# A change to a kernel

A Trainium2 kernel in raw Bass. Each change is traced through the code before it is run; then its result is given, and at the end why.

## The inputs

From the reference program:

~~~python
kernel_name = 'mk_flamingo_gated_d1_seqx_r8_4c4abb'
~~~

The reference program's inputs, by name, type and shape:

~~~text
x: float32 [16, 128, 256]
ctx_2048: float32 [16, 128, 256]
g_xattn: float32 [1]
g_ffn: float32 [1]
L0_xattn_gamma: float32 []
L0_ffn_ln1_w: float32 [256]
L0_ffn_ln2_w: float32 [256]
L0_ffn_wq: float32 [256, 2048]
L0_ffn_wk: float32 [256, 512]
L0_ffn_wv: float32 [256, 512]
L0_ffn_wo: float32 [2048, 256]
L0_ffn_gate_w: float32 [32, 256]
L0_ffn_bias_e: float32 [32]
L0_ffn_weg: float32 [32, 256, 128]
L0_ffn_weu: float32 [32, 256, 128]
L0_ffn_wed: float32 [32, 128, 256]
L0_ffn_wsg: float32 [256, 128]
L0_ffn_wsu: float32 [256, 128]
L0_ffn_wsd: float32 [128, 256]
~~~

## The kernel

This version passes the check below. Parts that the changes do not touch are left out, as marked.

~~~python
from contextlib import ExitStack
import numpy as np
import concourse.bass as bass
from concourse import mybir
F32 = mybir.dt.float32
BF16 = mybir.dt.bfloat16
I32 = mybir.dt.int32
U32 = mybir.dt.uint32
ALU = mybir.AluOpType
ACT = mybir.ActivationFunctionType
AX = mybir.AxisListType
P = 128
# ... lines 13 to 18 stand in the diff
E, TOPK, I = 32, 4, 128
EPS_LN, EPS_RMS, NORM_MIN = 1e-5, 1e-6, 1e-12
THETA = 10000.0
MASKED = -1e30
T = NB * S
REGION = T + P
SHARED_ROW = E * REGION
X_ROWS = SHARED_ROW + T
ROUTED_TILES = (T * TOPK - E) // P + E + 1
TILES = NB + ROUTED_TILES
# ... lines 29 to 35 stand in the diff
NCONST = _at
def constant_table():
    t = np.zeros((P, NCONST), np.float32)
    def put(name, value):
        a, b = COLS[name]
        t[:, a:b] = value
    p = np.arange(P)
    put("ident", np.eye(P))
    put("before", p[:, None] < p[None, :])
    put("causal", np.where(p[None, :] <= p[:, None], 0.0, MASKED))
    inv = (1.0 / THETA ** (np.arange(0, D, 2, dtype=np.float32) / np.float32(D))).astype(np.float32)
    ang = np.arange(S, dtype=np.float32)[:, None] * inv[None, :]
    cos = np.repeat(np.cos(ang), 2, axis=1)
    sin = np.repeat(np.sin(ang), 2, axis=1)
    sin[:, 0::2] *= -1
    scale = 1.0 / np.sqrt(np.float32(D))
    put("q_cos", cos * scale)
# ... lines 53 to 63 stand in the diff
    put("region", np.arange(E)[None, :] * REGION)
# ... lines 65 to 76 stand in the diff
        def bank(name, n=1):
            return stack.enter_context(nc.psum_tensor(name, [P, n, 512], F32))
        def sem(name):
            return stack.enter_context(nc.semaphore(name))
        tab = sb("tab", [P, NCONST])
        col = {k: tab[:, a:b] for k, (a, b) in COLS.items()}
        ident = col["ident"]
        before16 = sb("before16", [P, P], BF16)
        causal16 = sb("causal16", [P, P], BF16)
        ident16 = sb("ident16", [P, P], BF16)
        ones16 = sb("ones16", [P, P], BF16)
        gates = sb("gates", [P, 3])
        tanhs = sb("tanhs", [P, 2])
        tgx = sb("tgx", [P, 1])
        lnw = sb("lnw", [P, 2, KT])
        bias_sb = sb("bias_sb", [P, E])
        x1 = sb("x1", [P, NB, H])
        stats = sb("stats", [P, 6])
        mv1 = sb("mv1", [P, 2])
        mv = sb("mv", [P, NB, 2])
        arg = sb("arg", [P, 2, NB])
        inv = sb("inv", [P, 2, NB])
        wq_sb = sb("wq_sb", [P, KT, HQ * D])
        wk_sb = sb("wk_sb", [P, KT, HKV * D])
# ... lines 101 to 193 stand in the diff
            def residual(dve, b):
                dve.wait_ge(xs["ret"], b + 1)
                nc.vector.scalar_tensor_tensor(ret2[:], ret[:], tgx[:], x1[:, b, :], ALU.mult, ALU.add
                                               ).then_inc(xs["x1"], 1)
                dve.wait_ge(xs["x1"], b + 1)
                nc.vector.bn_stats(stats[:], ret2[:]).then_inc(xs["st2"], 1)
                dve.wait_ge(xs["st2"], b + 1)
                nc.vector.tensor_scalar(x1[:, b, :], ret2[:], 1.0, None, ALU.mult)
                nc.vector.bn_aggr(mv1[:], stats[:]).then_inc(xs["agg2"], 1)
                dve.wait_ge(xs["agg2"], b + 1)
# ... lines 204 to 396 stand in the diff
        oh_all = sb("oh_all", [P, NB, TOPK, E])
        slots_all = sb("slots_all", [P, NB, TOPK])
        rw_all = sb("rw_all", [P, NB, TOPK])
        counts = sb("counts", [P, E])
        counts16 = sb("counts16", [P, E], BF16)
        tick_v = sb("tick_v", [P, 2])
        tick_p = sb("tick_p", [P, 3])
        wsem = sem("moe_weights")
        wsem2 = sem("moe_weights2")
        s_sh = [sem(f"shared_rows{i}") for i in range(2)]
        s_sc = [sem(f"scattered{i}") for i in range(2)]
        def hold_v():
            nc.vector.tensor_copy(tick_v[:, 0:1], tick_v[:, 1:2])
        def hold_p(u=0):
            return nc.gpsimd.tensor_tensor(tick_p[:, u:u + 1], tick_p[:, 2:3], tick_p[:, 2:3], ALU.add)
        def load_expert_weights(sp, lo, hi, done):
            sp.dma_start(gu[:, lo:hi, :, 0:I], weg[lo:hi].rearrange("e (t p) i -> p (e t) i", p=P)).then_inc(done, 16)
            sp.dma_start(gu[:, lo:hi, :, I:2 * I], weu[lo:hi].rearrange("e (t p) i -> p (e t) i", p=P)).then_inc(done, 16)
        EARLY = E // 2
        with ExitStack() as pf:
            def fsb(name, shape, dt=F32):
                return pf.enter_context(nc.sbuf_tensor(name, shape, dt))
# ... lines 419 to 422 left out
            v_sb = fsb("v_sb", [P, 2, HKV * D])
# ... lines 424 to 432 left out
            negmax = fsb("fnegmax", [P, 2, GQ])
# ... lines 434 to 455 left out
            wsum = fsb("wsum", [P, 1])
            wmax = fsb("wmax", [P, 1])
            wrec = fsb("wrec", [P, 1])
            fs = {n: sem("f_" + n) for n in (
                "wo", "init", "pool_init", "zr", "htp", "ht", "proj", "cs", "rope", "v", "tp", "qk", "s", "max", "exp", "rinv",
                "norm", "ptp", "pt", "otp", "ot", "y", "resid", "rstd", "xn", "rtp", "rt", "logit", "rmax", "rexp",
                "route", "prefix", "slot", "mix", "weights")}
# ... lines 463 to 470 stand in the diff
                sp.dma_start(gu[:, E, :, 0:I], wsg.rearrange("(t p) i -> p t i", p=P)).then_inc(wsem, 16)
                sp.dma_start(gu[:, E, :, I:2 * I], wsu.rearrange("(t p) i -> p t i", p=P)).then_inc(wsem, 16)
                sp.dma_start(dn[:, E], wsd).then_inc(wsem, 16)
                load_expert_weights(sp, 0, EARLY, wsem)
                sp.dma_start(dn[:, 0:E], wed.rearrange("e i h -> i e h")).then_inc(wsem, 16)
            def pe_head_transpose(pe, b):
                pe.wait_ge(fs["zr"], b + 1)
                if later(b):
                    pe.wait_ge(fs["qk"], 5 * b)
                for t in range(KT):
                    last = nc.tensor.transpose(tp_b[:, t * P:(t + 1) * P], zr[:, t * P:(t + 1) * P], ident)
                last.then_inc(fs["htp"], 1)
            def pe_project(pe, b, c):
                if c == 0:
                    pe.wait_ge(fs["ht"], 2 * b + 2)
                if c == 0 and later(b):
                    pe.wait_ge(fs["cs"], 10 * b - 2)
                if c == 1 and later(b):
# ... lines 489 to 496 left out
                at = max(c - 2, 0) * GQ * D
                for t in range(KT):
                    last = nc.tensor.matmul(pj_b[c % 2], h_t[:, t], w[:, t, at:at + GQ * D], start=(t == 0), stop=(t == KT - 1))
# ... lines 500 to 509 left out
            def pe_scores(pe, b, u, g):
                if g == 0:
                    pe.wait_ge(fs["qk"], 5 * b + 5)
                if g >= 2:
                    pe.wait_ge(fs["exp"], 16 * b + 4 * (g - 1))
                elif later(b):
                    pe.wait_ge(fs["exp"], 16 * b - 8 + 4 * (g + 1))
# ... lines 517 to 561 left out
            def act_copy_scaled(dst, src, w, done):
                for t in range(KT):
                    nc.scalar.activation(dst[:, t], src[:, t * P:(t + 1) * P], ACT.Copy, scale=lnw[:, w, t:t + 1]
                                         ).then_inc(done, 1)
# ... lines 566 to 586 left out
            def act_exp(act, b, g):
# ... lines 588 to 592 left out
                for j in range(GQ):
                    nc.scalar.activation(pr[:, g % 2, j], s_b[g % 2][:, j * S:(j + 1) * S], ACT.Exp,
                                         bias=negmax[:, g % 2, j:j + 1], accum_out=sums[:, g % 2, j:j + 1]
                                         ).then_inc(fs["exp"], 1)
# ... lines 597 to 615 left out
            def dve_rotate(dve, b, r):
                c = 0 if r == 0 else r + 1
                bank = pj_b[c % 2]
# ... lines 619 to 622 left out
                nc.vector.tensor_tensor(r_cos[:].rearrange("p (h d) -> p h d", h=GQ), bank.rearrange("p (h d) -> p h d", h=GQ),
                                        col[cs].unsqueeze(1).to_broadcast([P, GQ, D]), ALU.mult).then_inc(fs["cs"], 1)
                pairs = "p (h d two) -> p h d two"
                nc.vector.tensor_tensor(
                    r_sin[:].rearrange(pairs, h=GQ, two=2), bank.rearrange(pairs, h=GQ, two=2)[:, :, :, ::-1],
                    col[sn].rearrange("p (d two) -> p d two", two=2).unsqueeze(1).to_broadcast([P, GQ, D // 2, 2]),
                    ALU.mult).then_inc(fs["cs"], 1)
            def dve_max(dve, b, g):
                dve.wait_ge(fs["s"], 4 * b + g + 1)
                nc.vector.tensor_reduce(negmax[:, g % 2], s_b[g % 2].rearrange("p (h s) -> p h s", h=GQ), AX.X, ALU.max,
                                        negate=True).then_inc(fs["max"], 1)
            def dve_normalize(dve, b, g):
                dve.wait_ge(fs["exp"], 16 * b + 4 * g + 4)
# ... lines 636 to 643 left out
            def dve_residual(dve, b):
# ... lines 645 to 649 left out
                nc.vector.tensor_tensor(r2[:], m_b[:, 0:H], z[:], ALU.add).then_inc(fs["resid"], 1)
                dve.wait_ge(fs["resid"], R + 2)
                nc.vector.bn_stats(stats[:], r2[:]).then_inc(fs["resid"], 1)
# ... lines 653 to 655 left out
                nc.vector.bn_aggr(mv1[:], stats[:]).then_inc(fs["resid"], 1)
# ... lines 657 to 660 left out
                nc.vector.tensor_tensor(rms_arg[:, 1:2], rms_arg[:, 0:1], mv1[:, 1:2], ALU.add).then_inc(fs["resid"], 1)
            def dve_rms(dve, b, u):
# ... lines 663 to 666 left out
                nc.vector.tensor_scalar(xn[:, u], r2[:], rms_inv[:], None, ALU.mult).then_inc(fs["xn"], 1)
            def dve_router_max(dve, b):
                dve.wait_ge(fs["logit"], b + 1)
                nc.vector.tensor_reduce(rneg[:], m_b[:, 0:E], AX.X, ALU.max, negate=True).then_inc(fs["rmax"], 1)
            def dve_choose(dve, b):
                R = 8 * b
                done = fs["route"]
                dve.wait_ge(fs["rexp"], b + 1)
                nc.vector.reciprocal(rrec[:], rsum[:]).then_inc(done, 1)
                dve.wait_ge(done, R + 1)
                nc.vector.tensor_scalar(both[:, 1], rexp[:], rrec[:], None, ALU.mult).then_inc(done, 1)
                dve.wait_ge(done, R + 2)
                nc.vector.tensor_tensor(biased[:], both[:, 1], bias_sb[:], ALU.add).then_inc(done, 1)
                dve.wait_ge(done, R + 3)
                hold_v()
                nc.vector.max(top8[:], biased[:]).then_inc(done, 1)
                dve.wait_ge(done, R + 4)
                hold_v()
                nc.vector.max_index(idx8[:], top8[:], biased[:]).then_inc(done, 1)
                dve.wait_ge(done, R + 5)
                nc.vector.tensor_copy(idxf[:], idx8[:, 0:TOPK]).then_inc(done, 1)
                dve.wait_ge(done, R + 6)
                nc.vector.tensor_tensor(oh[:], col["iota_e"].unsqueeze(1).to_broadcast([P, TOPK, E]),
                                        idxf[:].unsqueeze(2).to_broadcast([P, TOPK, E]), ALU.is_equal).then_inc(done, 1)
                dve.wait_ge(done, R + 7)
                with nc.allow_low_precision(reason="a sum of ones and zeros that is one or zero"):
                    nc.vector.tensor_reduce(mask16[:], oh[:].rearrange("p k e -> p e k"), AX.X, ALU.add
                                            ).then_inc(done, 1)
# ... lines 695 to 729 left out
                nc.gpsimd.tensor_tensor(rms_inv[:], rms_arg[:, 1:2], col["power"][:, 0:1], ALU.pow).then_inc(fs["rstd"], 1)
# ... lines 731 to 744 left out
                def body(b, u, prep=True, route=True):
                    pe_scores(pe, b, u, 0)
                    if prep:
                        pe_head_transpose(pe, b + 1)
                    pe_scores(pe, b, u, 1)
                    if prep:
                        pe_project(pe, b + 1, 0)
                        pe_project(pe, b + 1, 1)
                    pe_probs_transpose(pe, b, 0)
                    if route:
                        pe_router_transpose(pe, b - 1, 1 - u)
                    if prep:
                        pe_project(pe, b + 1, 2)
                    pe_weigh(pe, b, u, 0)
                    pe_scores(pe, b, u, 2)
                    if prep:
                        pe_chunk_transpose(pe, b + 1, 0)
                    pe_probs_transpose(pe, b, 1)
                    if route:
                        pe_logits(pe, b - 1)
                    if prep:
                        pe_project(pe, b + 1, 3)
                    pe_weigh(pe, b, u, 1)
                    pe_scores(pe, b, u, 3)
                    if prep:
                        pe_chunk_transpose(pe, b + 1, 1)
                    pe_probs_transpose(pe, b, 2)
                    if prep:
                        pe_project(pe, b + 1, 4)
                    pe_weigh(pe, b, u, 2)
                    if prep:
                        pe_chunk_transpose(pe, b + 1, 2)
                        pe_project(pe, b + 1, 5)
                    pe_probs_transpose(pe, b, 3)
                    if route:
                        pe_prefix(pe, b - 1)
                    if prep:
                        pe_chunk_transpose(pe, b + 1, 3)
                    pe_out(pe, b, 0, HQ - GQ)
                    pe_weigh(pe, b, u, 3)
                    if prep:
                        pe_chunk_transpose(pe, b + 1, 4)
                    pe_out(pe, b, HQ - GQ, HQ)
# ... lines 788 to 806 left out
                def body(b, u, prep=True, route=True):
                    act_exp(act, b, 0)
                    if prep:
                        act_head_transpose(act, b + 1)
                    act_exp(act, b, 1)
                    if prep:
                        act_values(act, b + 1, 1 - u)
                    act_probs(act, b, 0)
                    if route:
                        act_router_transpose(act, b - 1)
                        act_shared_rows(act, b - 1, 1 - u)
                    act_weighed(act, b, 0)
                    act_exp(act, b, 2)
                    if prep:
                        act_chunk(act, b + 1, 1 - u, 0)
                    act_probs(act, b, 1)
                    if route:
                        act_route(act, b - 1)
                    act_weighed(act, b, 1)
                    act_exp(act, b, 3)
                    if prep:
                        act_chunk(act, b + 1, 1 - u, 1)
                    act_probs(act, b, 2)
                    act_weighed(act, b, 2)
                    if prep:
                        act_chunk(act, b + 1, 1 - u, 2)
                    act_probs(act, b, 3)
                    if prep:
                        act_chunk(act, b + 1, 1 - u, 3)
                    act_weighed(act, b, 3)
                    if prep:
                        act_chunk(act, b + 1, 1 - u, 4)
# ... lines 839 to 855 left out
                def body(b, u, prep=True, route=True):
                    if prep:
                        dve_norm_rows(dve, b + 1)
                    dve_max(dve, b, 0)
                    if route:
                        dve_residual(dve, b - 1)
                    dve_max(dve, b, 1)
                    dve_normalize(dve, b, 0)
                    if route:
                        dve_rms(dve, b - 1, 1 - u)
                    if prep:
                        dve_rotate(dve, b + 1, 0)
                    dve_normalize(dve, b, 1)
                    if prep:
                        dve_rotate(dve, b + 1, 1)
                    dve_max(dve, b, 2)
                    if route:
                        dve_router_max(dve, b - 1)
                    if prep:
                        dve_rotate(dve, b + 1, 2)
                    dve_normalize(dve, b, 2)
                    dve_max(dve, b, 3)
                    if route:
                        dve_choose(dve, b - 1)
                    if prep:
                        dve_rotate(dve, b + 1, 3)
                    dve_normalize(dve, b, 3)
                    if route:
                        dve_slots(dve, b - 1, 1 - u)
                    if prep:
                        dve_rotate(dve, b + 1, 4)
# ... lines 887 to 907 left out
                def body(b, u, prep=True, route=True):
                    if route:
                        pool_rms(pool, b - 1)
                    if prep:
                        for r in range(5):
                            pool_rotate(pool, b + 1, r)
                    if route:
                        pool_scatter(pool, b - 1, 1 - u)
# ... lines 916 to 963 left out
        with nc.Block() as block:
# ... lines 965 to 1021 left out
            def _(pe):
                nc.tensor.matmul(cnt_b[:, 0:E], ones16[:], counts16[:], start=True, stop=True).then_inc(bs["count"], 1)
# ... lines 1024 to 1031 left out
                def expert_of(s):
                    at = tile_tab[0:1, 0, bass.ds(s, 1)] if in_loop(s) else tile_tab[0:1, 0, s:s + 1]
# ... lines 1034 to 1077 left out
            def _(act):
                def step(s, j):
# ... lines 1080 to 1090 left out
                    if in_loop(s) or 3 <= s:
# ... lines 1092 to 1096 left out
                        at = y_tiles[s - 3]
# ... lines 1098 to 1244 left out
~~~

## The check

Each version is built for the chip and then run in the instruction-level simulator with its race detector on. The run must end, and the outputs must be finite and agree with the reference within bounds. A version can fail by a data race, a semaphore race, a deadlock, NaN or inf, wrong values, a read of memory that it has not written, or a refusal by the build. The simulator fills memory that was never written with NaN and refuses most reads of bytes that still belong to an earlier tile. The race detector takes semaphore waits and drains, with what follows from them, as order. Queue order serves between TensorE's matmuls and transposes, except in the row-tile case below; on another engine it does not order a compute instruction's write after an earlier compute instruction's read, whatever the distance. It also counts as data races, when nothing orders them, two engines on one PSUM bank and 32-partition quadrant, reads included; two matmuls from different row tiles of one tiling mode into one bank and quadrant; and two Pool instructions in which different Q7 cores both read or both write the same 16 partitions, the cores being counted from each operand's start partition. A wait on an engine's compute instruction covers its earlier compute instructions. Most reads of SBUF or PSUM bytes last written under another tensor's name are refused, padding included.

## Change 1, to the kernel above

~~~diff
--- before.py
+++ after.py
@@ -13,6 +13,8 @@
 NB, S, H = 16, 128, 256
 KT = H // P
 XH, XD, XL = 8, 16, 256
+QB = NB // 4
+RING = 4
 NPAR = 2
 HQ, HKV, D = 16, 4, 128
 GQ = HQ // HKV
@@ -29,7 +31,7 @@
 Y_ROWS = TILES * P
 COLS, _at = {}, 0
 for _name, _n in (("ident", P), ("before", P), ("causal", P), ("q_cos", D), ("q_sin", D), ("k_cos", D),
-                  ("k_sin", D), ("parity", 2), ("unit_row", 2), ("keep_row", 2), ("ones_mask", NPAR * 32),
+                  ("k_sin", D), ("head_row", XH), ("ones_mask", NPAR * 32),
                   ("iota_e", E), ("region", E), ("power", 2 * NB), ("tile_no", 1)):
     COLS[_name] = (_at, _at + _n)
     _at += _n
@@ -53,11 +55,7 @@
     put("q_sin", sin * scale)
     put("k_cos", cos)
     put("k_sin", sin)
-    odd = (p // XD) % 2
-    put("parity", np.stack([odd == 0, odd == 1], 1))
-    first = np.stack([p % 32 == XD, p % 32 == 0], 1)
-    put("unit_row", first)
-    put("keep_row", ~first)
+    put("head_row", p[:, None] % XH == np.arange(XH)[None, :])
     half = np.arange(32) // XD
     put("ones_mask", np.concatenate([half == 0, half == 1])[None, :])
     put("iota_e", np.arange(E)[None, :])
@@ -65,12 +63,14 @@
     put("power", -0.5)
     put("tile_no", p[:, None])
     return t
-def row_of_head(parity):
-    return XD if parity == 0 else 0
+def later(b, n=1):
+    return not isinstance(b, int) or b >= n
 def build(nc, x, ctx_in, g_xattn, g_ffn, gamma, ln1_w, ln2_w, wq, wk, wv, wo, gate_wt, bias_e,
           weg, weu, wed, wsg, wsu, wsd, consts, out):
     x_rows = nc.dram_tensor("x_rows", (X_ROWS, H), F32, kind="Internal").ap()
     y_rows = nc.dram_tensor("y_rows", (Y_ROWS, H), F32, kind="Internal").ap()
+    q_dram = nc.dram_tensor("q_dram", (RING, 3, XD, XH, XL), BF16, kind="Internal").ap()
+    k_dram = nc.dram_tensor("k_dram", (RING, 3, XD, XH, XL), BF16, kind="Internal").ap()
     with ExitStack() as stack:
         def sb(name, shape, dt=F32):
             return stack.enter_context(nc.sbuf_tensor(name, shape, dt))
@@ -101,93 +101,152 @@
         wv_sb = sb("wv_sb", [P, KT, HKV * D])
         gate_sb = sb("gate_sb", [P, KT, E])
         banks = bank("banks", 8)
+        s_tab = sem("s_tab")
         s_in = sem("s_in")
         s_x = [sem(f"s_x{i}") for i in range(4)]
         s_w = sem("s_w")
         with ExitStack() as px:
             def xsb(name, shape, dt=F32):
                 return px.enter_context(nc.sbuf_tensor(name, shape, dt))
-            ctxb = xsb("ctxb", [P, 2, XL])
-            q_par = xsb("q_par", [P, 2, NPAR, XL])
-            q_aug = xsb("q_aug", [P, 2, NPAR, XL])
-            k_aug = xsb("k_aug", [P, 2, NPAR, XL])
-            q_inv = xsb("q_inv", [P, NB, NPAR])
-            negmax = xsb("negmax", [P, NPAR, 2, P])
+            ctx_sb = xsb("ctx_sb", [P, RING, XL])
+            q_norm = xsb("q_norm", [P, 2, XL])
+            x_zero = xsb("x_zero", [P, XL])
+            q_rest = xsb("q_rest", [P, XL])
+            k_rest = xsb("k_rest", [P, XL])
+            q_parts = xsb("q_parts", [P, 2, 3, XL], BF16)
+            k_parts = xsb("k_parts", [P, RING, 3, XL], BF16)
+            q_stack = xsb("q_stack", [P, RING, XH, XL], BF16)
+            k_stack = xsb("k_stack", [P, RING, XH, XL], BF16)
+            negmax = xsb("negmax", [P, 2, XH])
+            max_rest = xsb("max_rest", [P, 2, XH])
+            max_parts = xsb("max_parts", [P, 2, 3, XH], BF16)
+            max_t = xsb("max_t", [3 * XH, XL], BF16)
+            head_sel = xsb("head_sel", [3 * XH, XH, P], BF16)
             v_t = xsb("v_t", [P, 2, NPAR, 2, P])
             ones_par = xsb("ones_par", [P, NPAR, 32])
             probs = xsb("probs", [P, 4, 2, 2, XL])
             den_r = xsb("den_r", [P, XL])
             ret = xsb("ret", [P, XL])
             ret2 = xsb("ret2", [P, XL])
-            s_ctx = [sem(f"s_ctx{i}") for i in range(2)]
             xs = {n: sem("x_" + n) for n in (
-                "setup", "tanh", "st", "mv", "arg", "inv", "qinv", "q", "kaug", "scores", "max", "mt", "qaug",
-                "tscores", "exp", "pv", "vtp", "vt", "rec", "ret", "x1", "st2", "mv2", "agg2", "arg2", "inv2", "cast")}
+                "setup", "tanh", "st", "mv", "arg", "inv", "q", "q_split", "k_split", "scores", "max", "max_split",
+                "mtp", "mt", "tscores", "exp", "pv", "vtp", "vt", "rec", "ret", "x1", "st2", "mv2", "agg2", "arg2",
+                "inv2", "cast")}
+            s_ctx = [sem(f"s_ctx{i}") for i in range(RING)]
+            s_st = [sem(f"s_st{i}") for i in range(RING)]
+            s_ld = [sem(f"s_ld{i}") for i in range(RING)]
             block = px.enter_context(nc.Block())
-            sc_b, t_b, pv_b, mt_b = banks[:, 0:2], (banks[:, 2:4], banks[:, 4:6]), banks[:, 6], banks[:, 7]
-            pv_t = banks[:, 7, 0:2 * P]
+            sc_b, t_b, pv_b = (banks[:, 0], banks[:, 1]), (banks[:, 2:4], banks[:, 4:6]), banks[:, 6]
+            mt_b, vt_b = banks[0:3 * XH, 7, 0:XL], banks[:, 7, XL:2 * XL]
+            def heads_of(unit):
+                return [2 * (2 * (unit % 2) + j) + unit // 2 for j in range(2)]
+            def store_parts(eng, b, j):
+                if later(b, RING):
+                    eng.wait_ge(s_ld[j], 24 * (b - j))
+                for split, parts, dram in ((xs["q_split"], q_parts[:, j % 2], q_dram),
+                                           (xs["k_split"], k_parts[:, j], k_dram)):
+                    eng.wait_ge(split, 4 * b + 4)
+                    for t in range(3):
+                        eng.dma_start(dram[j, t].rearrange("i h l -> h i l"), parts[:, t]).then_inc(s_st[j], 16)
+            def load_stacks(eng, b, j):
+                eng.wait_ge(s_st[j], 24 * (b - j) + 96)
+                if later(b, RING):
+                    eng.wait_ge(xs["tscores"], 4 * b - 12)
+                for t in range(3):
+                    n = 3 if t < 2 else 2
+                    at = 3 * XD * t
+                    eng.dma_start(q_stack[at:at + n * XD, j], q_dram[j, 0:n].rearrange("t i h l -> (t i) (h l)")
+                                  ).then_inc(s_ld[j], 16)
+                    eng.dma_start(k_stack[at:at + n * XD, j], k_dram[j, t:t + 1].rearrange("t i h l -> t i (h l)")
+                                  .to_broadcast([n, XD, XH * XL])).then_inc(s_ld[j], 16)
             @block.sync
             def _(sp):
-                sp.dma_start(tab[:], consts).then_inc(s_in, 16)
-                for i in range(4):
-                    q = NB // 4
-                    sp.dma_start(x1[:, q * i:q * i + q, :],
-                                 x[q * i:q * i + q].rearrange("b s h -> s b h")).then_inc(s_x[i], 16)
-                for b in range(2):
-                    sp.dma_start(ctxb[:, b], ctx_in[b]).then_inc(s_ctx[b], 16)
-                for i, g in enumerate((g_xattn, g_ffn, gamma)):
-                    sp.dma_start(gates[:, i:i + 1], g.partition_broadcast(P)).then_inc(s_in, 16)
-                sp.dma_start(lnw[:, 0], ln1_w).then_inc(s_in, 16)
-                sp.dma_start(lnw[:, 1], ln2_w).then_inc(s_in, 16)
-                sp.dma_start(bias_sb[:], bias_e.partition_broadcast(P)).then_inc(s_in, 16)
+                sp.dma_start(x1[:, 0:QB, :], x[0:QB].rearrange("b s h -> s b h")).then_inc(s_x[0], 16)
+                for i in range(1, 4):
+                    sp.dma_start(x1[:, QB * i:QB * (i + 1), :],
+                                 x[QB * i:QB * (i + 1)].rearrange("b s h -> s b h")).then_inc(s_x[i], 16)
+                for b in range(RING - 1):
+                    store_parts(sp, b, b)
+                    load_stacks(sp, b, b)
                 sp.dma_start(gate_sb[:], gate_wt).then_inc(s_w, 16)
                 for w_sb, w in ((wk_sb, wk), (wv_sb, wv), (wq_sb, wq)):
                     sp.dma_start(w_sb[:], w.rearrange("(t p) n -> p t n", p=P)).then_inc(s_w, 16)
-            def augment_keys(dve, b, u):
-                dve.wait_ge(s_ctx[u], 8 * (b - u) + 16)
-                if not isinstance(b, int) or b >= 2:
-                    dve.wait_ge(xs["tscores"], 4 * b - 4)
-                for e in range(NPAR):
-                    nc.vector.tensor_scalar(k_aug[:, u, e], ctxb[:, u], col["keep_row"][:, e:e + 1],
-                                            col["unit_row"][:, e:e + 1], ALU.mult, ALU.add).then_inc(xs["kaug"], 1)
-            def inverse_roots(pool, arg_sem, inv_sem, n):
+            def inverse_roots(pool, arg_sem, n, first, count, done):
                 pool.wait_ge(arg_sem, n)
-                nc.gpsimd.tensor_tensor(inv[:, 0:n, :], arg[:, 0:n, :],
-                                        col["power"].rearrange("p (a b) -> p a b", a=2)[:, 0:n], ALU.pow
-                                        ).then_inc(inv_sem, 1)
+                nc.gpsimd.tensor_tensor(inv[:, 0:count, first:first + QB] if count == 1 else inv[:],
+                                        arg[:, 0:count, first:first + QB] if count == 1 else arg[:],
+                                        col["power"].rearrange("p (a b) -> p a b", a=2)[:, 0:count, 0:QB if count == 1 else NB],
+                                        ALU.pow).then_inc(done, 1)
+            def split(pool, b, src, parts, rest, done):
+                if later(b):
+                    pool.wait_ge(done, 4 * b)
+                nc.gpsimd.tensor_tensor(parts[:, 0], src, x_zero[:], ALU.add).then_inc(done, 1)
+                pool.wait_ge(done, 4 * b + 1)
+                nc.gpsimd.tensor_tensor(rest[:], src, parts[:, 0], ALU.subtract).then_inc(done, 1)
+                pool.wait_ge(done, 4 * b + 2)
+                nc.gpsimd.tensor_tensor(parts[:, 1], rest[:], x_zero[:], ALU.add).then_inc(done, 1)
+                pool.wait_ge(done, 4 * b + 3)
+                nc.gpsimd.tensor_tensor(parts[:, 2], rest[:], parts[:, 1], ALU.subtract).then_inc(done, 1)
             @block.gpsimd
             def _(pool):
-                nc.gpsimd.memset(negmax[:], 0.0).then_inc(xs["setup"], 1)
+                nc.gpsimd.memset(x_zero[:], 0.0).then_inc(xs["setup"], 1)
+                pool.wait_ge(xs["setup"], 1)
+                pool.wait_ge(s_tab, 16)
+                inverse_roots(pool, xs["arg"], 1, 0, 1, xs["inv"])
+                def parts(b, j):
+                    u = j % 2
+                    if later(b, 2):
+                        pool.wait_ge(s_st[(j - 2) % RING], 24 * (b - 2 - (j - 2) % RING) + 96)
+                    pool.wait_ge(xs["q"], b + 1)
+                    split(pool, b, q_norm[:, u], q_parts[:, u], q_rest, xs["q_split"])
+                    pool.wait_ge(s_ctx[j], 4 * (b - j) + 16)
+                    if later(b, RING):
+                        pool.wait_ge(xs["vtp"], b - RING + 1)
+                    split(pool, b, ctx_sb[:, j], k_parts[:, j], k_rest, xs["k_split"])
+                parts(0, 0)
                 nc.gpsimd.memset(v_t[:], 0.0).then_inc(xs["setup"], 1)
                 nc.gpsimd.memset(ones16[:], 1.0).then_inc(xs["setup"], 1)
-                pool.wait_ge(s_in, 7 * 16)
-                inverse_roots(pool, xs["arg"], xs["inv"], 1)
-                inverse_roots(pool, xs["arg2"], xs["inv2"], 2)
+                parts(1, 1)
+                parts(2, 2)
+                for g in range(1, NB // QB):
+                    inverse_roots(pool, xs["arg"], g + 1, QB * g, 1, xs["inv"])
+                parts(3, 3)
+                with pool.Fori(0, NB // RING - 1) as i:
+                    for j in range(RING):
+                        parts(RING * i + RING + j, j)
+                inverse_roots(pool, xs["arg2"], 2, 0, 2, xs["inv2"])
             def queries(dve, b, u):
-                if not isinstance(b, int) or b >= 2:
-                    dve.wait_ge(xs["scores"], 4 * b - 4)
-                for e in range(NPAR):
-                    nc.vector.tensor_scalar(q_par[:, u, e], x1[:, b, :], mv[:, b, 0:1], q_inv[:, b, e:e + 1],
-                                            ALU.subtract, ALU.mult).then_inc(xs["q"], 1)
-            def maxima(dve, b, unit):
-                par, half = unit // 2, unit % 2
-                dve.wait_ge(xs["scores"], 4 * b + unit + 1)
-                if not isinstance(b, int) or b >= 1:
-                    dve.wait_ge(xs["mt"], b)
-                first = 64 * half + row_of_head(par)
-                nc.vector.tensor_reduce(
-                    negmax[:, par, :, first:first + 33:32].rearrange("p t j -> p j t"),
-                    sc_b.rearrange("p j (t l) -> p j t l", t=2), AX.X, ALU.max, negate=True
-                ).then_inc(xs["max"], 1)
-            def add_maxima(dve, b, u):
-                dve.wait_ge(xs["mt"], b + 1)
-                dve.wait_ge(xs["q"], 2 * b + 2)
-                if not isinstance(b, int) or b >= 2:
-                    dve.wait_ge(xs["tscores"], 4 * b - 4)
-                nc.vector.tensor_tensor(q_aug[:, u], mt_b.rearrange("p (e q) -> p e q", e=NPAR), q_par[:, u],
-                                        ALU.add).then_inc(xs["qaug"], 1)
+                if later(b, 2):
+                    dve.wait_ge(xs["q_split"], 4 * b - 4)
+                nc.vector.tensor_scalar(q_norm[:, u], x1[:, b, :], mv[:, b, 0:1], inv[:, 0, bass.ds(b, 1)],
+                                        ALU.subtract, ALU.mult).then_inc(xs["q"], 1)
+            def maximum(dve, b, h):
+                dve.wait_ge(xs["scores"], XH * b + h + 1)
+                if h == 0 and later(b):
+                    dve.wait_ge(xs["max_split"], 4 * b)
+                nc.vector.tensor_reduce(negmax[:, :, h:h + 1].rearrange("p t a -> p (t a)"),
+                                        sc_b[h % 2].rearrange("p (t l) -> p t l", t=2), AX.X, ALU.max, negate=True
+                                        ).then_inc(xs["max"], 1)
+            def split_maxima(dve, b):
+                done = xs["max_split"]
+                dve.wait_ge(xs["max"], XH * b + XH)
+                if later(b):
+                    dve.wait_ge(xs["mtp"], b)
+                nc.vector.tensor_copy(max_parts[:, :, 0], negmax[:]).then_inc(done, 1)
+                dve.wait_ge(done, 4 * b + 1)
+                nc.vector.tensor_tensor(max_rest[:], negmax[:], max_parts[:, :, 0], ALU.subtract).then_inc(done, 1)
+                dve.wait_ge(done, 4 * b + 2)
+                nc.vector.tensor_copy(max_parts[:, :, 1], max_rest[:]).then_inc(done, 1)
+                dve.wait_ge(done, 4 * b + 3)
+                nc.vector.tensor_tensor(max_parts[:, :, 2], max_rest[:], max_parts[:, :, 1], ALU.subtract
+                                        ).then_inc(done, 1)
+            def keep_maxima(dve, b):
+                dve.wait_ge(xs["mtp"], b + 1)
+                if later(b):
+                    dve.wait_ge(xs["tscores"], 4 * b)
+                nc.vector.tensor_copy(max_t[:], mt_b).then_inc(xs["mt"], 1)
             def divide(dve, b):
-                dve.wait_ge(xs["pv"], 4 * b + 4)
+                dve.wait_ge(xs["pv"], 2 * b + 2)
                 nc.vector.reciprocal(den_r[:], pv_b[:, XL:2 * XL]).then_inc(xs["rec"], 1)
                 dve.wait_ge(xs["rec"], b + 1)
                 nc.vector.tensor_tensor(ret[:], pv_b[:, 0:XL], den_r[:], ALU.mult).then_inc(xs["ret"], 1)
@@ -204,193 +263,206 @@
                 nc.vector.tensor_scalar(mv[:, b, :], mv1[:], 1.0, None, ALU.mult).then_inc(xs["mv2"], 1)
             @block.vector
             def _(dve):
-                for b in range(NB):
-                    dve.wait_ge(s_x[b // 4], 16)
-                    if b:
-                        dve.wait_ge(xs["mv"], b)
-                    nc.vector.bn_stats(stats[:], x1[:, b, :]).then_inc(xs["st"], 1)
-                    dve.wait_ge(xs["st"], b + 1)
-                    nc.vector.bn_aggr(mv[:, b, :], stats[:]).then_inc(xs["mv"], 1)
-                dve.wait_ge(xs["mv"], NB)
-                nc.vector.tensor_scalar_add(arg[:, 0, :], mv[:, :, 1], EPS_LN).then_inc(xs["arg"], 1)
-                dve.wait_ge(s_in, 7 * 16)
+                for g in range(NB // QB):
+                    dve.wait_ge(s_x[g], 16)
+                    for b in range(QB * g, QB * (g + 1)):
+                        if b:
+                            dve.wait_ge(xs["mv"], b)
+                        nc.vector.bn_stats(stats[:], x1[:, b, :]).then_inc(xs["st"], 1)
+                        dve.wait_ge(xs["st"], b + 1)
+                        nc.vector.bn_aggr(mv[:, b, :], stats[:]).then_inc(xs["mv"], 1)
+                    dve.wait_ge(xs["mv"], QB * (g + 1))
+                    nc.vector.tensor_scalar_add(arg[:, 0, QB * g:QB * (g + 1)], mv[:, QB * g:QB * (g + 1), 1], EPS_LN
+                                                ).then_inc(xs["arg"], 1)
+                    if g == 0:
+                        dve.wait_ge(xs["inv"], 1)
+                        for b in range(RING - 1):
+                            queries(dve, b, b % 2)
+                dve.wait_ge(s_tab, 16)
+                dve.wait_ge(s_in, 6 * 16)
                 nc.vector.tensor_copy(before16[:], col["before"]).then_inc(xs["cast"], 1)
                 nc.vector.tensor_copy(causal16[:], col["causal"]).then_inc(xs["cast"], 1)
                 nc.vector.tensor_copy(ident16[:], ident).then_inc(xs["cast"], 1)
                 nc.vector.tensor_copy(ones_par[:], col["ones_mask"].rearrange("p (a b) -> p a b", a=2)
                                       ).then_inc(xs["cast"], 1)
+                nc.vector.tensor_copy(head_sel[:], col["head_row"][0:3 * XH].unsqueeze(2).to_broadcast([3 * XH, XH, P])
+                                      ).then_inc(xs["cast"], 1)
                 dve.wait_ge(xs["tanh"], 1)
                 nc.vector.tensor_tensor(tgx[:], tanhs[:, 0:1], gates[:, 2:3], ALU.mult).then_inc(xs["cast"], 1)
-                dve.wait_ge(xs["inv"], 1)
-                for e in range(NPAR):
-                    nc.vector.tensor_scalar(q_inv[:, :, e], inv[:, 0, :], col["parity"][:, e:e + 1], None,
-                                            ALU.mult).then_inc(xs["qinv"], 1)
-                dve.wait_ge(xs["qinv"], 2)
-                dve.wait_ge(xs["cast"], 5)
-                dve.wait_ge(xs["setup"], 3)
-                augment_keys(dve, 0, 0)
-                queries(dve, 0, 0)
-                queries(dve, 1, 1)
-                for unit in range(4):
-                    maxima(dve, 0, unit)
-                def body(b, u, first=False, last=False, ahead=True):
-                    add_maxima(dve, b, u)
+                dve.wait_ge(xs["cast"], 6)
+                for h in range(XH):
+                    maximum(dve, 0, h)
+                def body(b, j, first=False, last=False, ahead=True):
+                    split_maxima(dve, b)
+                    if ahead:
+                        queries(dve, b + 3, (j + 3) % 2)
+                    if not last:
+                        maximum(dve, b + 1, 0)
+                        maximum(dve, b + 1, 1)
+                    keep_maxima(dve, b)
                     if not first:
                         divide(dve, b - 1)
                     if not last:
-                        maxima(dve, b + 1, 0)
+                        maximum(dve, b + 1, 2)
+                        maximum(dve, b + 1, 3)
                     if not first:
                         residual(dve, b - 1)
                     if not last:
-                        maxima(dve, b + 1, 1)
-                        augment_keys(dve, b + 1, 1 - u)
-                        maxima(dve, b + 1, 2)
-                        maxima(dve, b + 1, 3)
-                    if ahead:
-                        queries(dve, b + 2, u)
+                        for h in range(4, XH):
+                            maximum(dve, b + 1, h)
                 body(0, 0, first=True)
-                with dve.Fori(0, (NB - 4) // 2) as i:
-                    b = 2 * i + 1
-                    body(b, 1)
-                    body(b + 1, 0)
-                body(NB - 3, 1)
-                body(NB - 2, 0, ahead=False)
-                body(NB - 1, 1, last=True, ahead=False)
+                dve.wait_ge(xs["inv"], NB // QB)
+                with dve.Fori(0, (NB - 4) // RING) as i:
+                    for j in range(RING):
+                        body(RING * i + 1 + j, (1 + j) % RING)
+                for b in range(NB - 3, NB):
+                    body(b, b % RING, ahead=False, last=(b == NB - 1))
                 divide(dve, NB - 1)
                 residual(dve, NB - 1)
                 dve.wait_ge(xs["mv2"], NB)
                 nc.vector.tensor_scalar_add(arg[:, 0, :], mv[:, :, 1], EPS_LN).then_inc(xs["arg2"], 1)
                 nc.vector.tensor_scalar(arg[:, 1, :], mv[:, :, 1], 1.0 + EPS_RMS, EPS_RMS * EPS_LN,
                                         ALU.mult, ALU.add).then_inc(xs["arg2"], 1)
-            def scores(pe, b, u, unit):
-                par, half = unit // 2, unit % 2
-                pe.wait_ge(xs["q"], 2 * b + par + 1)
-                if unit == 0:
-                    pe.wait_ge(s_ctx[u], 8 * (b - u) + 16)
-                if unit or not isinstance(b, int) or b >= 1:
-                    pe.wait_ge(xs["max"], 4 * b + unit)
-                for j in range(2):
-                    r = 64 * half + 32 * j
-                    for t in range(2):
-                        last = nc.tensor.matmul(sc_b[:, j, t * XL:(t + 1) * XL], q_par[r:r + 32, u, par, t * P:(t + 1) * P],
-                                                ctxb[r:r + 32, u], start=True, stop=True)
+            def scores(pe, b, j, h):
+                if h == 0:
+                    pe.wait_ge(s_ld[j], 24 * (b - j) + 96)
+                if h >= 2 or later(b):
+                    pe.wait_ge(xs["max"], XH * b + h - 1)
+                for t in range(2):
+                    last = nc.tensor.matmul(sc_b[h % 2][:, t * XL:(t + 1) * XL], q_stack[:, j, h, t * P:(t + 1) * P],
+                                            k_stack[:, j, h], start=True, stop=True)
                 last.then_inc(xs["scores"], 1)
-            def transpose_values(pe, b, u):
-                if not isinstance(b, int) or b >= 1:
-                    pe.wait_ge(xs["qaug"], b)
-                pe.wait_ge(s_ctx[u], 8 * (b - u) + 16)
+            def transpose_values(pe, b, j):
+                if later(b):
+                    pe.wait_ge(xs["mt"], b)
+                pe.wait_ge(xs["k_split"], 4 * b + 4)
                 for t in range(2):
-                    last = nc.tensor.transpose(pv_t[:, t * P:(t + 1) * P], ctxb[:, u, t * P:(t + 1) * P], ident)
+                    for c in range(3):
+                        last = nc.tensor.matmul(vt_b[:, t * P:(t + 1) * P], k_parts[:, j, c, t * P:(t + 1) * P], ident16[:],
+                                                start=(c == 0), stop=(c == 2))
                 last.then_inc(xs["vtp"], 1)
             def transpose_maxima(pe, b):
-                pe.wait_ge(xs["max"], 4 * b + 4)
-                for par in range(NPAR):
+                pe.wait_ge(xs["max_split"], 4 * b + 4)
+                pe.wait_ge(xs["vt"], 2 * b + 2)
+                for t in range(2):
+                    last = nc.tensor.matmul(mt_b[:, t * P:(t + 1) * P], max_parts[:, t].rearrange("p c h -> p (c h)"),
+                                            ident16[:], start=True, stop=True)
+                last.then_inc(xs["mtp"], 1)
+            def shifted_scores(pe, b, j, unit):
+                if unit == 0:
+                    pe.wait_ge(xs["mt"], b + 1)
+                if unit >= 2 or later(b):
+                    pe.wait_ge(xs["exp"], 4 * b + unit - 1)
+                for n, h in enumerate(heads_of(unit)):
+                    bank = t_b[unit % 2][:, n]
                     for t in range(2):
-                        last = nc.tensor.transpose(mt_b[:, par * XL + t * P:par * XL + (t + 1) * P],
-                                                   negmax[:, par, t], ident)
-                last.then_inc(xs["mt"], 1)
-            def shifted_scores(pe, b, u, unit):
-                par, half = unit // 2, unit % 2
-                pe.wait_ge(xs["qaug"], b + 1)
-                pe.wait_ge(xs["kaug"], 2 * b + par + 1)
-                if unit >= 2 or not isinstance(b, int) or b >= 1:
-                    pe.wait_ge(xs["exp"], 4 * b + unit - 1)
-                for j in range(2):
-                    r = 64 * half + 32 * j
+                        nc.tensor.matmul(bank[:, t * XL:(t + 1) * XL], k_stack[:, j, h, t * P:(t + 1) * P],
+                                         q_stack[:, j, h], start=(t == 0), stop=False, skip_group_check=True)
                     for t in range(2):
-                        last = nc.tensor.matmul(t_b[unit % 2][:, j, t * XL:(t + 1) * XL],
-                                                k_aug[r:r + 32, u, par, t * P:(t + 1) * P],
-                                                q_aug[r:r + 32, u, par], start=True, stop=True)
+                        last = nc.tensor.matmul(bank[:, t * XL:(t + 1) * XL], head_sel[:, h], max_t[:],
+                                                start=False, stop=(t == 1), skip_group_check=True)
                 last.then_inc(xs["tscores"], 1)
-            def weigh_values(pe, b, u, unit):
-                par, half = unit // 2, unit % 2
-                pe.wait_ge(xs["exp"], 4 * b + unit + 1)
-                if unit == 0:
-                    if not isinstance(b, int) or b >= 1:
-                        pe.wait_ge(xs["ret"], b)
+            def weigh_values(pe, b, u, par):
+                pe.wait_ge(xs["exp"], 4 * b + 2 * par + 2)
+                if par == 0 and later(b):
+                    pe.wait_ge(xs["ret"], b)
                 for t in range(2):
-                    for j in range(2):
-                        r = 64 * half + 32 * j
-                        nc.tensor.matmul(pv_b[r:r + 32, 0:XL], v_t[:, u, par, t, r:r + 32], probs[:, unit, j, t],
+                    for strip in range(4):
+                        r = 32 * strip
+                        nc.tensor.matmul(pv_b[r:r + 32, 0:XL], v_t[:, u, par, t, r:r + 32],
+                                         probs[:, 2 * par + strip // 2, strip % 2, t],
                                          start=(par == 0 and t == 0), stop=(par == 1 and t == 1), skip_group_check=True)
                 for t in range(2):
-                    for j in range(2):
-                        r = 64 * half + 32 * j
-                        last = nc.tensor.matmul(pv_b[r:r + 32, XL:2 * XL], ones_par[:, par], probs[:, unit, j, t],
+                    for strip in range(4):
+                        r = 32 * strip
+                        last = nc.tensor.matmul(pv_b[r:r + 32, XL:2 * XL], ones_par[:, par],
+                                                probs[:, 2 * par + strip // 2, strip % 2, t],
                                                 start=False, stop=(par == 1 and t == 1), skip_group_check=True)
                 last.then_inc(xs["pv"], 1)
             @block.tensor
             def _(pe):
-                pe.wait_ge(s_in, 7 * 16)
-                pe.wait_ge(xs["cast"], 5)
+                pe.wait_ge(xs["cast"], 6)
                 transpose_values(pe, 0, 0)
-                for unit in range(4):
-                    scores(pe, 0, 0, unit)
-                def body(b, u, last=False):
-                    pe.wait_ge(xs["vt"], 2 * b + 2)
+                for h in range(XH):
+                    scores(pe, 0, 0, h)
+                def body(b, j, first=False, last=False):
+                    def ahead(*heads):
+                        for h in heads:
+                            if not last:
+                                scores(pe, b + 1, (j + 1) % RING, h)
+                    ahead(0, 1)
+                    if first:
+                        pe.wait_ge(xs["setup"], 3)
+                    else:
+                        weigh_values(pe, b - 1, (j + 1) % 2, 1)
                     transpose_maxima(pe, b)
-                    shifted_scores(pe, b, u, 0)
-                    shifted_scores(pe, b, u, 1)
+                    ahead(2)
+                    shifted_scores(pe, b, j, 0)
+                    shifted_scores(pe, b, j, 1)
+                    ahead(3, 4)
+                    shifted_scores(pe, b, j, 2)
+                    ahead(5)
+                    weigh_values(pe, b, j % 2, 0)
+                    shifted_scores(pe, b, j, 3)
+                    ahead(6, 7)
                     if not last:
-                        scores(pe, b + 1, 1 - u, 0)
-                    shifted_scores(pe, b, u, 2)
-                    weigh_values(pe, b, u, 0)
-                    if not last:
-                        scores(pe, b + 1, 1 - u, 1)
-                    shifted_scores(pe, b, u, 3)
-                    weigh_values(pe, b, u, 1)
-                    if not last:
-                        scores(pe, b + 1, 1 - u, 2)
-                        transpose_values(pe, b + 1, 1 - u)
-                    weigh_values(pe, b, u, 2)
-                    if not last:
-                        scores(pe, b + 1, 1 - u, 3)
-                    weigh_values(pe, b, u, 3)
-                body(0, 0)
-                with pe.Fori(0, (NB - 2) // 2) as i:
-                    body(2 * i + 1, 1)
-                    body(2 * i + 2, 0)
-                body(NB - 1, 1, last=True)
+                        transpose_values(pe, b + 1, (j + 1) % RING)
+                body(0, 0, first=True)
+                with pe.Fori(0, (NB - 4) // RING) as i:
+                    for j in range(RING):
+                        body(RING * i + 1 + j, (1 + j) % RING)
+                for b in range(NB - 3, NB):
+                    body(b, b % RING, last=(b == NB - 1))
+                weigh_values(pe, NB - 1, 1, 1)
             def exponentials(act, b, unit):
                 act.wait_ge(xs["tscores"], 4 * b + unit + 1)
-                if not isinstance(b, int) or b >= 1:
-                    act.wait_ge(xs["pv"], 4 * b + unit - 3)
+                if later(b):
+                    act.wait_ge(xs["pv"], 2 * b - 1 + unit // 2)
                 nc.scalar.activation(probs[:, unit], t_b[unit % 2].rearrange("p j (t l) -> p j t l", t=2), ACT.Exp,
                                      scale=XD ** -0.5).then_inc(xs["exp"], 1)
             def keep_values(act, b, u):
                 act.wait_ge(xs["vtp"], b + 1)
-                if not isinstance(b, int) or b >= 2:
-                    act.wait_ge(xs["pv"], 4 * b - 4)
+                if later(b, 2):
+                    act.wait_ge(xs["pv"], 2 * b - 2)
                 for par in range(NPAR):
-                    src = pv_t[:, 0:2 * P].rearrange("p (t j n) -> p t j n", t=2, j=4)
+                    src = vt_b.rearrange("p (t j n) -> p t j n", t=2, j=4)
                     dst = v_t[:, u, par].rearrange("p t (j n) -> p t j n", j=4)
                     nc.scalar.copy(dst[:, :, :, par * XD:par * XD + XD], src[:, :, :, par * XD:par * XD + XD]
                                    ).then_inc(xs["vt"], 1)
             @block.scalar
             def _(act):
-                act.wait_ge(s_in, 7 * 16)
+                act.dma_start(tab[:], consts).then_inc(s_tab, 16)
+                for j in range(RING):
+                    act.dma_start(ctx_sb[:, j], ctx_in[j]).then_inc(s_ctx[j], 16)
+                for n, g in enumerate((g_xattn, g_ffn, gamma)):
+                    act.dma_start(gates[:, n:n + 1], g.partition_broadcast(P)).then_inc(s_in, 16)
+                act.dma_start(lnw[:, 0], ln1_w).then_inc(s_in, 16)
+                act.dma_start(lnw[:, 1], ln2_w).then_inc(s_in, 16)
+                act.dma_start(bias_sb[:], bias_e.partition_broadcast(P)).then_inc(s_in, 16)
+                act.wait_ge(s_in, 6 * 16)
                 nc.scalar.activation(tanhs[:], gates[:, 0:2], ACT.Tanh).then_inc(xs["tanh"], 1)
                 act.wait_ge(xs["setup"], 3)
                 keep_values(act, 0, 0)
-                def load_context(b, u):
-                    act.wait_ge(xs["scores"], 4 * b - 4)
-                    act.wait_ge(xs["vtp"], b - 1)
-                    act.wait_ge(xs["kaug"], 2 * b - 2)
-                    act.dma_start(ctxb[:, u], ctx_in[b]).then_inc(s_ctx[u], 16)
-                def body(b, u, ahead=True, last=False):
-                    if ahead:
-                        load_context(b + 2, u)
-                    for unit in range(4):
-                        exponentials(act, b, unit)
-                    if not last:
-                        keep_values(act, b + 1, 1 - u)
+                def body(b, j):
+                    exponentials(act, b, 0)
+                    if later(b) and not (isinstance(b, int) and b + 2 >= NB):
+                        load_stacks(act, b + 2, (j + 2) % RING)
+                    exponentials(act, b, 1)
+                    exponentials(act, b, 2)
+                    if not isinstance(b, int):
+                        act.wait_ge(xs["k_split"], 4 * b)
+                        act.dma_start(ctx_sb[:, (j + 3) % RING], ctx_in[b + 3]).then_inc(s_ctx[(j + 3) % RING], 16)
+                    exponentials(act, b, 3)
+                    if not isinstance(b, int) or b + 3 < NB:
+                        store_parts(act, b + 3, (j + 3) % RING)
+                    if not isinstance(b, int) or b + 1 < NB:
+                        keep_values(act, b + 1, (j + 1) % 2)
                 body(0, 0)
-                with act.Fori(0, (NB - 4) // 2) as i:
-                    body(2 * i + 1, 1)
-                    body(2 * i + 2, 0)
-                body(NB - 3, 1)
-                body(NB - 2, 0, ahead=False)
-                body(NB - 1, 1, ahead=False, last=True)
+                with act.Fori(0, (NB - 4) // RING) as i:
+                    for j in range(RING):
+                        body(RING * i + 1 + j, (1 + j) % RING)
+                for b in range(NB - 3, NB):
+                    body(b, b % RING)
         nc.all_engine_barrier()
         gu = sb("gu", [P, E + 1, KT, 2 * I])
         dn = sb("dn", [P, E + 1, H])
@@ -463,8 +535,6 @@
             block = pf.enter_context(nc.Block())
             pj_b, tp_b, pt_b, s_b, o_b, m_b = (banks[:, 0], banks[:, 1]), banks[:, 2], banks[:, 3], \
                 (banks[:, 4], banks[:, 5]), banks[:, 6], banks[:, 7]
-            def later(b, n=1):
-                return not isinstance(b, int) or b >= n
             @block.sync
             def _(sp):
                 sp.dma_start(wo_sb[:], wo.rearrange("(h d) n -> d h n", d=D)).then_inc(fs["wo"], 16)
~~~

### Trace

1. The diff, in order.
   - Constants: `QB=4`, `RING=4`. `parity`, `unit_row` and `keep_row` leave `COLS`; `head_row` (8 columns) enters. `later` moves to module level.
   - DRAM: `q_dram` and `k_dram`, a ring of four slots.
   - SBUF: `ctx_sb`, `q_norm`, bf16 parts, stacks, `max_*`, `head_sel`. Semaphores: `s_tab`, `s_st`, `s_ld`, and a four-slot `s_ctx`.
   - Banks: 0 and 1 scores, 2–5 shifted scores, 6 weighted sum, 7 split into `mt_b` and `vt_b`.
   - SP stores and loads batches 0–2. ACT loads the table and the context, then handles batches 3–15.
   - Pool splits q and context into three bf16 parts. DVE computes maxima per head and splits them. PE contracts over 128 stacked rows.

2. Is the arithmetic right? Loads fill rows 0–47 with q0,q1,q2 against k0 three times, 48–95 the same against k1, and 96–127 with q0,q1 against k2. That gives eight products, all but q2·k2, on all 128 partitions. The store's `"i h l -> h i l"` makes row 16h+i head h. `heads_of(unit)` gives head 2·strip+par, matching `weigh_values`, whose probs index `2*par+strip//2, strip%2` is (unit, j). `head_row` is `p % 8 == h`, and rows of `max_t` are c·8+h, so `head_sel[:, h]` adds the three parts of head h's negated maximum to every row. Value columns come from three matmuls by `ident16`. The values are consistent.

3. Does the DRAM ring order itself? Each batch has six stores (96) and six loads (96). At b=4, j=0 the store waits `s_ld[0]>=96`, so batch 0's loads are done; the load waits `s_st[0]>=192` and `tscores>=4`, so batch 0's shifted scores are done with the stacks. At b=15, j=3 the values are 288, 384 and 48, the last being batch 11's end. ACT's trips 0, then 1–12, store 3–15; trips 1–13 load 3–15. No batch is missed.

4. Can Pool overwrite parts while a store still reads them? `parts(b)` waits for the store of b-2: b=6, j=2 gives `s_st[0]>=192`, batch 4. `q_parts` has two slots, so this suffices. `k_parts[j]` of b-4 was covered by the wait in `parts(b-2)`, and PE's read by `vtp>=b-3`. `rest` is rewritten only after `done>=4*b`, and every dependent Pool step has its own wait. `ctx_sb` slot (b+3)%4 belonged to b-1, and ACT waits `k_split>=4*b` before reloading it. `q_norm` waits `q_split>=4*b-4`, batch b-2. Closed.

5. Score banks: `scores(b,h)` waits `max>=8b+h-1`. For b=1, h=0 that is 7, batch 0's head 6, the previous user of bank 0; h=1 waits 8. For b=0, h=2 it waits 1. DVE waits `scores>=8b+h+1`. `negmax` rewrites wait `max_split>=4b`; `max_parts` waits `mtp>=b`; `max_t` waits `tscores>=4b`.

6. Bank 7 has three engines in one bank, which the Trainium skill's PSUM page counts as a collision if simultaneous, whatever the columns. Order: vt(b) by PE; ACT reads, `vt=2b+2`; `transpose_maxima` waits for that; DVE reads after `mtp`; `transpose_values(b+1)` waits `mt>=b+1`. This is strictly serial. A start flag clears written-bits only, and each earlier group in the bank has finished, so no sum is lost.

7. Banks 2–5: t=0 starts and clears the bank, t=1 finds clear bits and overwrites, then the K=24 matmuls add. Could K=24 after K=128 count as different row tiles? Both start at row 0 and belong to different tiling modes, and the rule concerns different tiles of one mode. Reuse: unit 0 of b waits `exp>=4b-1`, unit 2 of b-1. Bank 6: par 0 starts per quadrant and waits `ret>=b`; the ones columns overwrite clear bits; `divide` waits `pv>=2b+2`. Probs units 0–1 wait `pv>=2b-1`, units 2–3 `2b`. `v_t` waits `pv>=2b-2`.

8. Start-up. DVE: group 0 stats, `arg`=1, Pool waits `s_tab` and gives `inv`=1, queries 0 and 1; query 2 waits `q_split>=4`, which `parts(0)` provides. Pool then sets `v_t` and `ones16` (`setup`=3), and splits 1 and 2 (the latter needs SP's store 0). The remaining `inv` groups need only DVE's later stats. `parts(3)` needs `q>=4`, from DVE `body(0)`, which follows batch 0's eight maxima. `cast` totals six: four casts, `head_sel`, `tgx`.

9. Steady trip, b=5. DVE splits max(5), queries 8 (needs `parts(6)`), maxima (6,0) and (6,1); PE's `ahead(0,1)` precedes. PE finishes weights of 4, so DVE's divide can follow `keep_maxima`. PE's `ahead(2)` needs maximum (6,0), and `shifted_scores(5,0)` needs `mt>=6`. ACT's store of 8 needs `parts(8)`: query 8 from this DVE trip, `ctx_in[8]` issued earlier in the same ACT trip, store 6 from trip 3, and `vtp>=5`. `keep_values(6)` follows, before PE needs it in trip 6. Tail: DVE, PE and ACT take 13–15 with `ahead=False` or guards, and PE closes with `weigh_values(15,1,1)`. No cycle appears.

10. DVE residuals write `x1` and `mv` rows whose query ran three trips earlier; waits on later DVE instructions cover those reads. The final `arg` rewrite follows `inv>=4`, so Pool's reads are done, and Pool's final `inv` write follows `arg2>=2`, after all queries. Removed `s_in` waits: tab readers now use `s_tab` on Pool and DVE, and PE reads only cast copies. `gates` readers wait 96, all six DMAs.

11. Build legality: DMAs are dtype-preserving, hence allowed on SP and ACT. Store and load have unequal shapes on the two sides with equal counts; the expert-weight loads likewise pair three and four dims. The k broadcast is on the DRAM side, while the SBUF side leads with its partitions, as the Trainium skill's DMA page wants. `negmax[:, :, h:h+1]` merges with a size-one dim of unequal stride; how the builder treats that is not printed. New SBUF is roughly 77 KiB over about 47 KiB, far from the limit.

12. The riskiest access is Pool's reuse of `k_parts[j]` against in-flight stores, closed by the `s_st` wait two batches earlier. What remains open is builder treatment of the reshapes. The forecast is a pass.

Verdict before the run: it passes the check (chance of passing: 75 in 100).

### Result

The version passed the check.

## Why change 1 passed

A near version deadlocked:

~~~text
DeadlockException: Deadlock detected!
simulate(): machine quiescent with 35 timeline(s) still parked — deadlock:
  core 0 I-102: parked on SemWait { wait: SyncWait { sync_type: semaphore, id: 114, ant_name: Some("x_q_split"), wait_mode: sem_ge_imm, wait_value: Some(16), wait_reg: None }, receive_overhead_ns: 0 }
  core 0 I-1197: parked on SemWait { wait: SyncWait { sync_type: semaphore, id: 117, ant_name: Some("x_max"), wait_mode: sem_ge_imm, wait_value: Some(1), wait_reg: None }, receive_overhead_ns: 29 }
[cut]
~~~

From that version to this one (the hunks that bear on the fault; 8 others are left out):

~~~diff
--- before.py
+++ after.py
@@ -146,28 +166,7 @@
                     sp.dma_start(x1[:, QB * i:QB * (i + 1), :],
                                  x[QB * i:QB * (i + 1)].rearrange("b s h -> s b h")).then_inc(s_x[i], 16)
-                def stack(b, j):
-                    u = j % 2
-                    if later(b, RING):
-                        sp.wait_ge(s_ld[j], 24 * (b - j))
-                    for split, parts, dram in ((xs["q_split"], q_parts[:, u], q_dram),
-                                               (xs["k_split"], k_parts[:, j], k_dram)):
-                        sp.wait_ge(split, 4 * b + 4)
-                        for t in range(3):
-                            sp.dma_start(dram[j, t].rearrange("i h l -> h i l"), parts[:, t]).then_inc(s_st[j], 16)
-                    sp.wait_ge(s_st[j], 24 * (b - j) + 96)
-                    if later(b, RING):
-                        sp.wait_ge(xs["tscores"], 4 * b - 12)
-                    for t in range(3):
-                        n = 3 if t < 2 else 2
-                        at = 3 * XD * t
-                        sp.dma_start(q_stack[at:at + n * XD, j], q_dram[j, 0:n].rearrange("t i h l -> (t i) (h l)")
-                                     ).then_inc(s_ld[j], 16)
-                        sp.dma_start(k_stack[at:at + n * XD, j], k_dram[j, t:t + 1].rearrange("t i h l -> t i (h l)")
-                                     .to_broadcast([n, XD, XH * XL])).then_inc(s_ld[j], 16)
-                for b in range(RING):
-                    stack(b, b)
-                with sp.Fori(0, NB // RING - 1) as i:
-                    for j in range(RING):
-                        stack(RING * i + RING + j, j)
+                for b in range(RING - 1):
+                    store_parts(sp, b, b)
+                    load_stacks(sp, b, b)
                 sp.dma_start(gate_sb[:], gate_wt).then_inc(s_w, 16)
                 for w_sb, w in ((wk_sb, wk), (wv_sb, wv), (wq_sb, wq)):
@@ -199,17 +200,16 @@
                     pool.wait_ge(xs["q"], b + 1)
                     split(pool, b, q_norm[:, u], q_parts[:, u], q_rest, xs["q_split"])
-                    if not later(b):
-                        pool.wait_ge(s_ctx[0], 16)
+                    pool.wait_ge(s_ctx[j], 4 * (b - j) + 16)
                     if later(b, RING):
                         pool.wait_ge(xs["vtp"], b - RING + 1)
-                    split(pool, b, ctx_all[:, b, :], k_parts[:, j], k_rest, xs["k_split"])
+                    split(pool, b, ctx_sb[:, j], k_parts[:, j], k_rest, xs["k_split"])
                 parts(0, 0)
                 nc.gpsimd.memset(v_t[:], 0.0).then_inc(xs["setup"], 1)
                 nc.gpsimd.memset(ones16[:], 1.0).then_inc(xs["setup"], 1)
-                for b in range(1, RING):
-                    parts(b, b)
+                parts(1, 1)
+                parts(2, 2)
                 for g in range(1, NB // QB):
                     inverse_roots(pool, xs["arg"], g + 1, QB * g, 1, xs["inv"])
-                    pool.wait_ge(s_ctx[g], 16)
+                parts(3, 3)
                 with pool.Fori(0, NB // RING - 1) as i:
                     for j in range(RING):
@@ -290,5 +290,4 @@
                 dve.wait_ge(xs["tanh"], 1)
                 nc.vector.tensor_tensor(tgx[:], tanhs[:, 0:1], gates[:, 2:3], ALU.mult).then_inc(xs["cast"], 1)
-                dve.wait_ge(xs["inv"], NB // QB)
                 dve.wait_ge(xs["cast"], 6)
                 for h in range(XH):
@@ -310,7 +311,6 @@
                         for h in range(4, XH):
                             maximum(dve, b + 1, h)
-                    if ahead:
-                        queries(dve, b + 3, (j + 3) % 2)
                 body(0, 0, first=True)
+                dve.wait_ge(xs["inv"], NB // QB)
                 with dve.Fori(0, (NB - 4) // RING) as i:
                     for j in range(RING):
~~~

The easiest place to break is the start-up order between Pool and DVE. `parts(3, 3)` waits `xs["q"]` at 4, and query 3 is issued only in DVE's `body(0)`, after batch 0's maxima. In this version Pool runs `inverse_roots` for g=1 to 3 before `parts(3, 3)`; these need only `arg`, which DVE's statistics give. DVE's `dve.wait_ge(xs["inv"], NB // QB)` stands after `body(0)`. Query 3 needs only the first group of `inv`.

The near version ran `for b in range(1, RING): parts(b, b)` before the later `inverse_roots`, and DVE waited for `inv` at 4 before its first maximum. Pool waited for query 3, DVE for `inv`: a cycle. The message fits: `x_max` at 1 is what `scores(0, 0, 2)` waits for, so PE was starved of the first maximum. `x_q_split` at 16 is likely SP's `stack(3, 3)`, starved of Pool's fourth split. The cut message names neither the Pool nor the DVE wait, so that pair is read from the code. By the code either move alone opens this cycle (not run). The rule, from the code: no engine may wait for a count whose producer sits behind that engine's own later instruction.

On a chip. No chip run of this version is shown, and a pass in the simulator leaves that open.

The trace in hindsight. The forecast was right. Step 8 decided it: the `inv` groups "need only DVE's later stats", and `parts(3)` comes after them. It did not quote DVE's wait on `inv` after `body(0)`, the other half of the protection.

False: step 10, "whose query ran three trips earlier". `residual(dve, b - 1)` runs in trip b and that query in trip b-4, four earlier (the first three batches are queried before the trips).

Step 11's "roughly 77 KiB over about 47 KiB" holds, read as the scope's tensors on top of those that stay allocated: by the printed shapes 77,792 bytes per partition, 76.0 KiB, over 47,084 bytes, 46.0 KiB.

The result settles step 11's doubt about merging `negmax[:, :, h:h+1]`: the build took it.

To carry over. When start-up work is reordered across engines in raw Bass, follow each preamble wait to the instruction that meets it, and check that this instruction does not stand behind a wait that needs the waiting engine's own later work.
